# A change to a kernel

A Trainium2 kernel in Tile for eight cores. Each change is traced through the code before it is run; then its result is given, and at the end why.

## The inputs

From the reference program:

~~~python
kernel_name = 'mk_seq_postln_d1_jaxref_r4_d491ce'
~~~

The reference program's inputs, by name, type and shape, before any split over the cores:

~~~text
L0_attn_x: bfloat16 [2, 2048, 256]
L0_attn_Wq_w: bfloat16 [256, 256]
L0_attn_Wq_b: bfloat16 [256]
L0_attn_Wk_w: bfloat16 [256, 256]
L0_attn_Wk_b: bfloat16 [256]
L0_attn_Wv_w: bfloat16 [256, 256]
L0_attn_Wv_b: bfloat16 [256]
L0_attn_convq_w: bfloat16 [256, 256, 3]
L0_attn_convq_b: bfloat16 [256]
L0_attn_convk_w: bfloat16 [256, 256, 3]
L0_attn_convk_b: bfloat16 [256]
L0_attn_qproj_w: bfloat16 [256, 512]
L0_attn_qproj_b: bfloat16 [256]
L0_attn_kproj_w: bfloat16 [256, 512]
L0_attn_kproj_b: bfloat16 [256]
L0_attn_tau1_w: bfloat16 [512, 1, 3]
L0_attn_tau1_b: bfloat16 [512]
L0_attn_tau2_w: bfloat16 [16, 512, 1]
L0_attn_tau2_b: bfloat16 [16]
L0_attn_del1_w: bfloat16 [512, 1, 3]
L0_attn_del1_b: bfloat16 [512]
L0_attn_del2_w: bfloat16 [16, 512, 1]
L0_attn_del2_b: bfloat16 [16]
L0_attn_out_w: bfloat16 [256, 256]
L0_attn_out_b: bfloat16 [256]
L0_ffn_weight: bfloat16 [256, 256]
L0_ffn_bias: bfloat16 [256]
L0_ffn_delta_w: bfloat16 [256, 8]
L0_ffn_delta_act: bfloat16 [1]
~~~

## The kernel

This version passes the check below. Parts that the changes do not touch are left out, as marked.

~~~python
from concourse import mybir
import concourse.bass as bass
f32 = mybir.dt.float32
bf16 = mybir.dt.bfloat16
i32 = mybir.dt.int32
ACT = mybir.ActivationFunctionType
ALU = mybir.AluOpType
AX = mybir.AxisListType
L, D = 2048, 256
GROUPS = [list(range(8))]
UQ = 256
NU = 16
# ... lines 13 to 23 left out
def kernel(tc, ins, outs):
    nc = tc.nc
    I = {k.replace("L0_attn_", "").replace("L0_ffn_", "f_"): v for k, v in ins.items()}
# ... lines 27 to 29 left out
    a_ = nc.snap(pid // 4)
    g_ = nc.snap(pid % 4)
    dr = nc.dram_tensor("gates", [8, 32, 512], bf16)
    with tc.tile_pool(name="sb", bufs=1) as sb, tc.tile_pool(
        name="wk", bufs=2
    ) as wk, tc.tile_pool(name="ps", bufs=1, space=bass.MemoryType.PSUM) as ps:
        def psA(shape, dt=f32):
            return ps.tile(shape, dt, name="psA", tag="A", bufs=2)
        def psB(shape, dt=f32):
            return ps.tile(shape, dt, name="psB", tag="B", bufs=3)
        def psO(shape, dt=f32):
            return ps.tile(shape, dt, name="psO", tag="O", bufs=1)
        wd = sb.tile([128, 2, 2, 6], bf16, name="wd")
        for k, n in enumerate(("tau1_w", "del1_w")):
            (nc.sync, nc.scalar)[k].dma_start(
                out=wd[:, k], in_=I[n].rearrange("(cc p par) one j -> p cc (par one j)", cc=2, p=128)
            )
        x_sb = sb.tile([128, 16, 256], bf16, name="x_sb")
        for q, e in enumerate((nc.sync, nc.scalar, nc.sync, nc.scalar)):
            e.dma_start(
                out=x_sb[:, 4 * q : 4 * q + 4, :],
                in_=x[0, 512 * q : 512 * q + 512, :].rearrange("(n p) c -> p n c", p=128),
# ... lines 52 to 59 stand in the diff
                out=C_sb[n][:], in_=I["conv%s_w" % n].rearrange("(oc p) i j -> p oc (i j)", p=128)
            )
        for n in ("k", "q"):
            W_sb[n] = sb.tile([128, 2, 256], bf16, name="W_" + n)
            nc.sync.dma_start(
                out=W_sb[n][:], in_=I["W%s_w" % n].rearrange("(ic p) c -> p ic c", p=128)
# ... lines 66 to 77 stand in the diff
                out=b1[:, 4 * k : 4 * k + 4].rearrange("p (cc par) -> p cc par", cc=2),
                in_=I[n].rearrange("(cc p par) -> p cc par", cc=2, p=128),
            )
        Wt2 = sb.tile([32, 512], bf16, name="Wt2")
        nc.gpsimd.dma_start(out=Wt2[0:16, :], in_=I["tau2_w"].rearrange("h c one -> h (c one)"))
        nc.gpsimd.dma_start(out=Wt2[16:32, :], in_=I["del2_w"].rearrange("h c one -> h (c one)"))
        b2 = sb.tile([32, 1], bf16, name="b2")
        nc.gpsimd.dma_start(out=b2[0:16, :], in_=I["tau2_b"].rearrange("(h one) -> h one", one=1))
        nc.gpsimd.dma_start(out=b2[16:32, :], in_=I["del2_b"].rearrange("(h one) -> h one", one=1))
# ... lines 87 to 129 left out
        with tc.manual_schedule(engines={E.PE, E.Activation, E.DVE, E.Pool}):
            warm = psO([128, 512])
            def dummies(n, t, first=True):
                for _ in range(n):
                    nc.tensor.matmul(
                        t[:, 256:512], lhsT=zero[:, 0:128], rhs=zero[:, 0:256],
                        start=first, stop=True, skip_group_check=True,
                    )
            gdum = sb.tile([1, 1], bf16, name="gdum")
            nc.scalar.activation(gdum[:], zero[0:1, 0:1], ACT.Gelu)
            dummies(14, warm)
            xT = sb.tile([128, 2, 2052], bf16, name="xT")
            nc.vector.memset(xT[:, :, 0:2], 0.0)
            nc.vector.memset(xT[:, :, 2050:2052], 0.0)
            QX = sb.tile([128, 2, 2048], bf16, name="QX")
            KX = sb.tile([128, 2, 2048], bf16, name="KX")
# ... lines 146 to 152 stand in the diff
                nc.vector.memset(cb[n][:], 0.0)
            for b in (32, 96):
                nc.vector.memset(cb["q"][b : b + 16], 1.0)
                nc.vector.memset(cb["q"][b : b + 1], 0.0)
# ... lines 157 to 167 stand in the diff
                    for cc in range(2):
                        nc.tensor.transpose(
                            pt[:, cc, 128 * n : 128 * n + 128],
                            x_sb[:, 4 * g4 + n, 128 * cc : 128 * cc + 128],
                            ident[:],
# ... lines 173 to 182 stand in the diff
            nc.vector.tensor_copy(b1f[:], b1[:])
# ... lines 184 to 190 stand in the diff
                    nc.tensor.matmul(
                        pd[:], lhsT=dg[:, 3 * i + j, :], rhs=xo[:, (i // 2) % 2, j : j + 512],
                        start=(j == 0), stop=(j == 2),
                    )
                return pd
            def conv_ew(i, e):
                acc = sb.tile([128, 512], f32, name="acc%d" % i)
                cc = (i // 2) % 2
                e.tensor_scalar(acc[:], xo[:, cc, 0:512], wdf[:, 3 * i : 3 * i + 1], None, op0=ALU.mult)
                for j in (1, 2):
                    e.scalar_tensor_tensor(
                        acc[:], xo[:, cc, j : j + 512], wdf[:, 3 * i + j : 3 * i + j + 1], acc[:],
                        op0=ALU.mult, op1=ALU.add,
                    )
                return acc
            def gelu(i, t):
                nc.scalar.activation(gl[:, i, :], t[:], ACT.Gelu, bias=b1f[:, i : i + 1])
# ... lines 208 to 239 stand in the diff
                pb_ = psB([128, 2, 3, 64])
                for qk, n in enumerate(("q", "k")):
                    hs = slice(64 * qk, 64 * qk + 64)
                    for j in range(3):
                        for oc in range(2):
                            nc.tensor.matmul(
                                pb_[:, qk, j, :],
                                lhsT=C_sb[n][:, oc, ic * 384 + j : ic * 384 + 384 : 3],
                                rhs=PT[:, 2 + oc, hs],
# ... lines 249 to 258 left out
            def foldA(cc):
                pa_ = psB([128, 2, 192])
                for qk, n in enumerate(("q", "k")):
                    k = 0
                    for ic in range(2):
                        for bt in (Bh, Bl):
                            nc.tensor.matmul(
                                pa_[:, qk, :], lhsT=W_sb[n][:, ic, 128 * cc : 128 * cc + 128],
                                rhs=bt[:, ic, qk].rearrange("p j h -> p (j h)"),
                                start=(k == 0), stop=(k == 3),
                            )
                            k += 1
                nc.vector.tensor_copy(Ah[:, cc].rearrange("p a j h -> p a (j h)"), pa_[:])
                nc.vector.tensor_tensor(
# ... lines 273 to 305 stand in the diff
                bt_, pbias = bqk[n]
                pbz = psB([128, 4])
                for j in range(3):
                    k = 0
                    for ic in range(2):
                        for bt in (Bh, Bl):
                            for half in range(2):
                                nc.tensor.matmul(
                                    pbz[64 * half : 64 * half + 64, j : j + 1], lhsT=bt[:, ic, qk, j, :],
                                    rhs=bt_[:, 0, ic : ic + 1], start=(k == 0), stop=(k == 3),
                                )
                            k += 1
                for oc in range(2):
                    for half in range(2):
                        nc.tensor.matmul(
                            pbz[64 * half : 64 * half + 64, 3:4], lhsT=PT[:, 2 + oc, 64 * qk : 64 * qk + 64],
                            rhs=bt_[:, 1, oc : oc + 1], start=(oc == 0), stop=(oc == 1),
                        )
                bc = sb.tile([128, 5], f32, name="bc_" + n)
                nc.vector.tensor_copy(bc[:, 0:4], pbz[:])
                nc.vector.tensor_copy(bc[:, 4:5], pbias[:])
# ... lines 327 to 373 stand in the diff
                    src = pk[half][:] if pool == "B" else pk[:, half]
                    if half == half_ev:
# ... lines 376 to 432 stand in the diff
                    nc.tensor.transpose(pt[:, cc, :], Wv_sb[:, 128 * cc : 128 * cc + 128], ident[0:64, 0:64])
                nc.scalar.copy(WvT[:], pt[:])
            def vproj(hf):
                pv = psB([128, 8, 64])
                for n in range(8):
                    for cc in range(2):
                        t0 = 2 + 128 * (8 * hf + n)
                        nc.tensor.matmul(
                            pv[:, n, :], lhsT=xT[:, cc, t0 : t0 + 128], rhs=WvT[:, cc, :],
                            start=(cc == 0), stop=(cc == 1),
                        )
# ... lines 444 to 463 stand in the diff
                for oc in range(2):
                    nc.tensor.transpose(pt[:, oc, :], ow_sb[:, oc, 128 * ch : 128 * ch + 128], ident[:])
                nc.scalar.copy(owT[:, ch, :].rearrange("p (a b) -> p a b", a=2), pt[:])
            obf = sb.tile([128, 256], f32, name="obf")
            xres = sb.tile([128, 4, 256], f32, name="xres")
            def resid():
                pob = psB([128, 256])
                for r in range(2):
                    nc.tensor.matmul(
                        pob[:], lhsT=bv_sb[:, r : r + 1].to_broadcast([128, 128]), rhs=owT[:, r, :],
# ... lines 474 to 481 left out
            rscb = sb.tile([128, 17], f32, name="rscb")
            wmul = sb.tile([128, 16], f32, name="wmul")
            fwf = sb.tile([128, 512], f32, name="fwf")
            def scales():
                nc.scalar.activation(sca[:, 0:16].rearrange("p (a b) -> p a b", a=2), dw_sb[:], ACT.Tanh, scale=4.0)
                nc.scalar.activation(sca[:, 16:17], da_sb[:], ACT.Tanh, scale=4.0)
                nc.scalar.activation(scb[:], sca[:], ACT.Exp, scale=0.34657359027997264)
                nc.scalar.activation(rscb[:], sca[:], ACT.Exp, scale=-0.34657359027997264)
                nc.gpsimd.tensor_scalar(wmul[:], scb[:, 0:16], scb[:, 16:17], None, op0=ALU.mult)
                nc.gpsimd.tensor_copy(fwf[:], fw_sb[:].rearrange("p a b -> p (a b)"))
            def quantise(dst, src, nb, inv_extra, mul_extra, e, sfx):
                am = wk.tile([128, nb], f32, name="am" + sfx)
# ... lines 494 to 519 stand in the diff
                )
                e.tensor_scalar(mg[:], mg[:], 1.0, 6291456.0, op0=ALU.max, op1=ALU.mult)
                e.tensor_tensor(xs[:], xs[:], mg[:], op=ALU.add)
                e.tensor_tensor(xs[:], xs[:], mg[:], op=ALU.subtract)
                e.tensor_tensor(
                    dst.rearrange("p (b k) -> p b k", k=32), xs[:].rearrange("p (b k) -> p b k", k=32),
                    pw[:].unsqueeze(2).to_broadcast([128, nb, 32]), op=ALU.mult,
                )
            fwq = sb.tile([128, 2, 256], bf16, name="fwq")
            fwT = sb.tile([128, 2, 256], bf16, name="fwT")
            wq = quantise(
                fwq[:].rearrange("p a b -> p (a b)"), fwf[:], 16, rscb[:, 0:16], wmul[:], nc.gpsimd, "w"
            )
            def fwt(dc):
                pt = psB([128, 2, 128], bf16)
                for oc in range(2):
                    nc.tensor.transpose(pt[:, oc, :], fwq[:, oc, 128 * dc : 128 * dc + 128], ident[:])
# ... lines 537 to 546 stand in the diff
                b = 64 * hh
                tl = psA([128, 1024])
                for c in range(2):
                    k0 = 1024 * kh + 512 * c
                    nc.tensor.matmul(
# ... lines 552 to 560 stand in the diff
            def mpath(u):
                qs, p = divmod(u, 2)
                q0 = UQ * qs
                mn = mneg[u % 2]
                pm = psB([128, 256])
                for qt in range(2):
                    nc.tensor.matmul(
                        pm[:, 128 * qt : 128 * qt + 128], lhsT=mn[:, qt, :], rhs=ident[:], start=True, stop=True
                    )
                for hh in range(2):
# ... lines 571 to 599 stand in the diff
                if s == 0:
                    Osb["ps", u] = psO([128, UQ])
                po = Osb["ps", u][:]
                for c in range(2):
                    for kk in range(2):
                        for hh in range(2):
                            kt = 4 * s + 2 * c + kk
                            q4 = 2 * hh + kk
                            nc.tensor.matmul(
                                po[32 * q4 : 32 * q4 + 32, :], lhsT=VX[:, kt, 2 * p + hh, :],
                                rhs=Pt[j, c, hh][:, kk, :], start=(kt < 2), stop=(kt >= 14),
                                skip_group_check=True,
                            )
                if s == 3:
                    ob = wk.tile([128, UQ], bf16, name="Osb", bufs=3)
                    nc.scalar.copy(ob[:], po)
                    Osb["sb", u] = ob
            snd = {}
            def norm(u):
# ... lines 619 to 630 left out
                nc.vector.tensor_tensor(
                    snd[qb][:, 2 * h : 2 * h + 2, 32 * p : 32 * p + 32].rearrange("q t (h d) -> q t h d", h=2),
                    pn[:, :, 0:32].rearrange("q t (h d) -> q t h d", h=2),
                    rl[:].unsqueeze(3).to_broadcast([128, 2, 2, 16]), op=ALU.mult,
                )
                if p == 1:
                    (nc.vector if u == 15 else nc.gpsimd).tensor_copy(
                        snd[qb][:, 4 + 2 * h : 4 + 2 * h + 2, :], snd[qb][:, 2 * h : 2 * h + 2, :]
                    )
# ... lines 640 to 645 stand in the diff
                nc.gpsimd.tensor_scalar(rs[:], ag[:, 1:2], 1e-5, None, op0=ALU.add)
                nc.gpsimd.tensor_tensor(rs[:], rs[:], mhalf[:], op=ALU.pow)
                return ag, rs
            def post(qb):
                e = nc.vector if qb == 3 else nc.gpsimd
                rc = wk.tile([128, 8, 64], bf16, name="rc")
# ... lines 652 to 655 left out
                    )
                    c_.wait_inc(rv, inc, acquire=[rc[:]])
                own = wk.tile([128, 256], bf16, name="own")
# ... lines 659 to 698 stand in the diff
                with tc.collective(replica_groups=GROUPS, shared_outs=[ev[:]], sems=1) as c_:
                    (rv,) = c_.sems
# ... lines 701 to 707 left out
            todo = {}
            def at(step, f, *args):
                todo.setdefault(step, []).append((f, args))
            def chain(step, gen):
# ... lines 712 to 764 stand in the diff
~~~

## The check

Each version is built for the chip and then run in the instruction-level simulator with its race detector on. The run must end, and the outputs must be finite and agree with the reference within bounds. A version can fail by a data race, a semaphore race, a deadlock, NaN or inf, wrong values, a read of memory that it has not written, or a refusal by the build. The simulator fills memory that was never written with NaN and refuses most reads of bytes that still belong to an earlier tile. Tile gives a tile its slot at its first write; tiles of one tag take their slots in the order in which the code first writes them, while other ready work may be reordered; a deadlock over slots is found when the kernel is built.

## Change 1, to the kernel above

~~~diff
--- before.py
+++ after.py
@@ -52,8 +52,6 @@
             )
         C_sb, W_sb = {}, {}
         P_sb = sb.tile([128, 512], bf16, name="P_sb")
-        nc.scalar.dma_start(out=P_sb[64:128, :], in_=I["kproj_w"][:, :])
-        nc.scalar.dma_start(out=P_sb[0:64, :], in_=I["qproj_w"][:, :])
         for n, e in (("k", nc.sync), ("q", nc.scalar)):
             C_sb[n] = sb.tile([128, 2, 768], bf16, name="C_" + n)
             e.dma_start(
@@ -66,12 +64,14 @@
             )
         ident = sb.tile([128, 128], bf16, name="ident")
         zero = sb.tile([128, 512], bf16, name="zero")
+        nc.vector.memset(ident[:], 1.0)
         nc.vector.memset(zero[:], 0.0)
-        nc.vector.memset(ident[:], 1.0)
         nc.gpsimd.affine_select(
             out=ident[:], in_=ident[:], compare_op=ALU.is_equal, fill=0.0, base=0,
             pattern=[[-1, 128]], channel_multiplier=1,
         )
+        nc.gpsimd.dma_start(out=P_sb[64:128, :], in_=I["kproj_w"][:, :])
+        nc.gpsimd.dma_start(out=P_sb[0:64, :], in_=I["qproj_w"][:, :])
         b1 = sb.tile([128, 8], bf16, name="b1")
         for k, n in enumerate(("tau1_b", "del1_b")):
             nc.gpsimd.dma_start(
@@ -146,7 +146,7 @@
             scl = sb.tile([32, 1], f32, name="scl")
             nc.vector.memset(scl[:], 0.5)
             nc.vector.memset(scl[0:16, :], 0.125)
-            W2T = sb.tile([128, 8, 32], bf16, name="W2T")
+            W2T = sb.tile([128, 8, 128], bf16, name="W2T")
             nc.vector.memset(W2T[:], 0.0)
             cb = {n: sb.tile([128, 1], f32, name="cb_" + n) for n in "qk"}
             for n in "qk":
@@ -157,11 +157,35 @@
                 nc.vector.memset(cb["k"][b : b + 1], 1.0)
             sel = sb.tile([128, 4, 2, 2, 128], bf16, name="sel")
             nc.gpsimd.memset(sel[:], 0.0)
+            selD = sb.tile([128, 2, 128], bf16, name="selD")
+            nc.gpsimd.memset(selD[:], 0.0)
+            dl = sb.tile([128, 2, 512], bf16, name="dl")
+            nc.gpsimd.memset(dl[:], 0.0)
+            mneg = [sb.tile([128, 2, 128], bf16, name="mneg%d" % i) for i in range(2)]
+            for t in mneg:
+                nc.gpsimd.memset(t[:], 0.0)
+            mhalf = sb.tile([128, 1], f32, name="mhalf")
+            nc.gpsimd.memset(mhalf[:], -0.5)
+            selN = sb.tile([128, 34], bf16, name="selN")
+            nc.gpsimd.memset(selN[:], 0.0)
+            VX = sb.tile([128, 16, 4, 32], bf16, name="VX")
+            nc.gpsimd.memset(VX[:], 1.0)
+            for q4 in range(4):
+                hh = q4 // 2
+                rows = slice(32 * q4, 32 * q4 + 32)
+                for c0, w, off in ((16 * hh, 16, 0), (32 + hh, 1, 16)):
+                    nc.gpsimd.affine_select(
+                        out=selN[rows, c0 : c0 + w], in_=selN[rows, c0 : c0 + w],
+                        compare_op=ALU.not_equal, fill=1.0, base=-off,
+                        pattern=[[-1, w]], channel_multiplier=1,
+                    )
             dg = sb.tile([128, 18, 128], bf16, name="dg")
             wdf = sb.tile([128, 24], f32, name="wdf")
             nc.vector.tensor_copy(wdf[:], wd[:].rearrange("p a b c -> p (a b c)"))
-            for i in range(18):
-                nc.vector.tensor_scalar(dg[:, i, :], ident[:], wdf[:, i : i + 1], None, op0=ALU.mult)
+            def diag(i0, i1):
+                for i in range(i0, i1):
+                    nc.vector.tensor_scalar(dg[:, i, :], ident[:], wdf[:, i : i + 1], None, op0=ALU.mult)
+            diag(0, 9)
             for g4 in range(4):
                 pt = psB([128, 2, 512], bf16)
                 for n in range(4):
@@ -173,10 +197,11 @@
                         )
                 dst = xT[:, :, 2 + 512 * g4 : 2 + 512 * g4 + 512]
                 dummies(2, warm)
-                if g4 != 1:
+                if g4 % 2:
                     nc.scalar.copy(dst, pt[:])
                 else:
                     nc.vector.tensor_copy(dst, pt[:])
+                    diag(9 if g4 == 0 else 14, 14 if g4 == 0 else 18)
             xo = sb.tile([128, 2, 514], bf16, name="xo")
             nc.vector.tensor_copy(xo[:], xT[:, :, bass.ds(g_ * 512 + 1, 514)])
             b1f = sb.tile([128, 8], f32, name="b1f")
@@ -184,7 +209,7 @@
             b2h = sb.tile([32, 1], f32, name="b2h")
             nc.vector.tensor_scalar(b2h[:], b2[:], 0.5, None, op0=ALU.mult)
             gl = sb.tile([128, 8, 512], bf16, name="gl")
-            pg = psO([32, 512])
+            pg = psO([128, 512])
             def conv_pe(i):
                 pd = psA([128, 512])
                 for j in range(3):
@@ -208,32 +233,19 @@
             def w2(i, first, last):
                 nc.tensor.matmul(pg[:], lhsT=W2T[:, i, :], rhs=gl[:, i, :], start=first, stop=last)
             c6 = conv_ew(6, nc.vector)
-            pt = psB([128, 4, 32], bf16)
+            PT = sb.tile([128, 4, 128], bf16, name="PT")
+            ptP = psB([128, 4, 128], bf16)
+            for k in range(4):
+                nc.tensor.transpose(ptP[:, k, :], P_sb[:, 128 * k : 128 * k + 128], ident[:])
+            ptW = psB([128, 4, 32], bf16)
             for i in range(4):
                 cc, par = i // 2, i % 2
                 nc.tensor.transpose(
-                    pt[:, i, :], Wt2[:, cc * 256 + par : cc * 256 + 256 : 2], ident[0:32, 0:32]
-                )
-            nc.vector.tensor_copy(W2T[:, 0:4, 0:16], pt[:, :, 0:16])
-            nc.vector.tensor_copy(W2T[:, 4:8, 16:32], pt[:, :, 16:32])
-            PT = sb.tile([128, 4, 128], bf16, name="PT")
-            pt = psB([128, 4, 128], bf16)
-            for k in range(4):
-                nc.tensor.transpose(pt[:, k, :], P_sb[:, 128 * k : 128 * k + 128], ident[:])
-            c7 = conv_ew(7, nc.vector)
-            nc.vector.tensor_copy(PT[:], pt[:])
-            gelu(0, conv_pe(0))
-            gelu(1, conv_pe(1))
-            gelu(2, conv_pe(2))
-            w2(0, True, False)
-            gelu(3, conv_pe(3))
-            gelu(6, c6)
-            w2(1, False, False)
-            gelu(4, conv_pe(4))
-            w2(2, False, False)
-            gelu(5, conv_pe(5))
-            w2(3, False, False)
-            gelu(7, c7)
+                    ptW[:, i, :], Wt2[:, cc * 256 + par : cc * 256 + 256 : 2], ident[0:32, 0:32]
+                )
+            nc.scalar.copy(PT[:], ptP[:])
+            nc.scalar.copy(W2T[:, 0:4, 0:16], ptW[:, :, 0:16])
+            nc.scalar.copy(W2T[:, 4:8, 16:32], ptW[:, :, 16:32])
             Bh = sb.tile([128, 2, 2, 3, 64], bf16, name="Bh")
             Bl = sb.tile([128, 2, 2, 3, 64], bf16, name="Bl")
             def foldB(ic):
@@ -273,33 +285,56 @@
                     Al[:, cc].rearrange("p a j h -> p a (j h)"), pa_[:],
                     Ah[:, cc].rearrange("p a j h -> p a (j h)"), op=ALU.subtract,
                 )
+            gelu(0, conv_pe(0))
+            gelu(1, conv_pe(1))
             foldB(0)
-            for i in (6, 4, 5, 7):
-                w2(i, False, i == 7)
+            c7 = conv_ew(7, nc.vector)
+            gelu(2, conv_pe(2))
+            gelu(3, conv_pe(3))
             foldB(1)
-            foldA(0)
-            foldA(1)
+            gelu(6, c6)
+            gelu(4, conv_pe(4))
+            gelu(5, conv_pe(5))
+            gelu(7, c7)
+            for k, i in enumerate((0, 1, 2, 3, 6, 4, 5, 7)):
+                w2(i, k == 0, k == 7)
             tg = sb.tile([32, 512], f32, name="tg")
-            nc.scalar.activation(tg[:], pg[:], ACT.Tanh, bias=b2h[:], scale=0.5)
+            nc.scalar.activation(tg[:], pg[0:32, :], ACT.Tanh, bias=b2h[:], scale=0.5)
             td = sb.tile([32, 512], bf16, name="td")
             nc.vector.tensor_scalar(td[:], tg[:], scl[:], scl[:], op0=ALU.mult, op1=ALU.add)
             with tc.collective(replica_groups=GROUPS, shared_outs=[dr[:]], sems=1) as cc_:
                 (recv,) = cc_.sems
                 inc = cc_.remote_dma_broadcast_einops(dr[:], td[:], remote_sem=recv, repeat="R p f -> S R p f")
                 cc_.wait_inc(recv, inc, acquire=[dr[:]])
-            tb = sb.tile([128, 2, 512], bf16, name="tb")
-            for pair in range(2):
+            tb = sb.tile([128, 4, 256], bf16, name="tb")
+            def tbload(c, half, e):
+                src = dr[bass.ds(a_ * 4 + c, 1), bass.ds(g_ * 4, 4), 256 * half : 256 * half + 256]
+                e.dma_start(
+                    out=tb[64 * half : 64 * half + 64, c, :],
+                    in_=src.rearrange("one h t -> (one h) t").unsqueeze(1).to_broadcast([4, 16, 256]),
+                )
+            for half, e in ((0, nc.sync), (1, nc.gpsimd)):
+                tbload(0, half, e)
+                src = dr.rearrange("(a pr hf) h t -> a hf pr h t", a=2, hf=2)[
+                    bass.ds(a_, 1), half, :, bass.ds(g_ * 4 + 16, 4), :
+                ]
+                e.dma_start(
+                    out=dl[64 * half : 64 * half + 4], in_=src.rearrange("one pr h t -> (one h) pr t")
+                )
+            for c in range(1, 4):
                 for half in range(2):
-                    src = dr[bass.ds(a_ * 4 + (2 * pair + half), 1), bass.ds(g_ * 4, 4), :]
-                    (nc.sync, nc.gpsimd)[half].dma_start(
-                        out=tb[64 * half : 64 * half + 64, pair, :],
-                        in_=src.rearrange("one h t -> (one h) t").unsqueeze(1).to_broadcast([4, 16, 512]),
-                    )
+                    tbload(c, half, nc.sync)
+            foldA(0)
+            foldA(1)
             for s, r0 in ((2, 0), (2, 16), (3, 48), (0, 0), (0, 48), (1, 16)):
                 nc.vector.tensor_copy(
                     sel[:, s].rearrange("q a p (hh r) -> q (a p) hh r", hh=2)[:, :, :, r0 : r0 + 16],
                     ident[:].rearrange("q (ap hh d) -> q ap hh d", hh=2, d=16),
                 )
+            nc.vector.tensor_tensor(
+                selD[:].rearrange("q p (hh r) -> q (p hh) r", hh=2)[:, :, 33], ident[:, 0:4], ident[:, 64:68],
+                op=ALU.add,
+            )
             btot, bed = {}, {}
             def biases(n):
                 qk = "qk".index(n)
@@ -327,47 +362,48 @@
                 tot = sb.tile([128, 1], f32, name="btot_" + n)
                 nc.vector.tensor_reduce(tot[:], bc[:], axis=AX.X, op=ALU.add)
                 btot[n], bed[n] = tot, bc
-            hi = {n: sb.tile([128, 2, 512], bf16, name="hi_" + n) for n in "qk"}
-            lo = {n: sb.tile([128, 2, 512], bf16, name="lo_" + n) for n in "qk"}
-            qp = sb.tile([128, 2, 512], f32, name="qp")
-            def project(n, pair, ccs=(0, 1), pp=None):
+            hi = {"k": sb.tile([128, 2, 512], bf16, name="hi_k"), "q": sb.tile([128, 4, 256], bf16, name="hi_q")}
+            lo = {"k": sb.tile([128, 2, 512], bf16, name="lo_k"), "q": sb.tile([128, 4, 256], bf16, name="lo_q")}
+            qp = sb.tile([128, 4, 256], f32, name="qp")
+            qf = sb.tile([128, 4, 256], f32, name="qf")
+            def project(n, c):
                 qk = "qk".index(n)
-                if pp is None:
-                    pp = psB([128, 512])
-                k = 6 * ccs[0]
-                for cc in ccs:
+                w = 512 if n == "k" else 256
+                pp = psB([128, w])
+                k = 0
+                for cc in range(2):
                     for at in (Ah, Al):
                         for j in range(3):
                             for half in range(2):
-                                t0 = 512 * (2 * pair + half) + j + 1
+                                t0 = 2 * w * c + w * half + j + 1
                                 nc.tensor.matmul(
                                     pp[64 * half : 64 * half + 64, :], lhsT=at[:, cc, qk, j, :],
-                                    rhs=xT[:, cc, t0 : t0 + 512], start=(k == 0), stop=(k == 11),
+                                    rhs=xT[:, cc, t0 : t0 + w], start=(k == 0), stop=(k == 11),
                                 )
                             k += 1
-                return pp
-            def edge(n, pair, pp):
-                if pair == 0:
+                        yield pp
+                if c == 0:
                     nc.vector.tensor_tensor(pp[0:64, 0:1], pp[0:64, 0:1], bed[n][0:64, 0:1], op=ALU.subtract)
+                elif c == (1 if n == "k" else 3):
+                    nc.vector.tensor_tensor(
+                        pp[64:128, w - 1 : w], pp[64:128, w - 1 : w], bed[n][64:128, 2:3], op=ALU.subtract
+                    )
+                if n == "k":
+                    nc.scalar.activation(hi["k"][:, c], pp[:], ACT.Identity, bias=btot["k"][:])
+                    nc.vector.scalar_tensor_tensor(
+                        lo["k"][:, c], pp[:], btot["k"][:], hi["k"][:, c], op0=ALU.add, op1=ALU.subtract
+                    )
                 else:
-                    nc.vector.tensor_tensor(
-                        pp[64:128, 511:512], pp[64:128, 511:512], bed[n][64:128, 2:3], op=ALU.subtract
-                    )
-            def kpieces(pair, pp):
-                edge("k", pair, pp)
-                nc.scalar.activation(hi["k"][:, pair], pp[:], ACT.Identity, bias=btot["k"][:])
-                nc.vector.scalar_tensor_tensor(
-                    lo["k"][:, pair], pp[:], btot["k"][:], hi["k"][:, pair], op0=ALU.add, op1=ALU.subtract
-                )
+                    nc.scalar.activation(qp[:, c], pp[:], ACT.Identity, bias=btot["q"][:])
             def krep(pair, p, pool, half_ev):
                 pk = [psB([128, 512]) for _ in range(2)] if pool == "B" else psA([128, 2, 512])
-                for m, t in enumerate((hi, lo)):
+                for m, (w, t) in enumerate(((sel[:, 2, :, p, :], hi["k"]), (sel[:, 3, :, p, :], lo["k"]), (None, dl))):
                     for half in range(2):
                         hb = slice(64 * half, 64 * half + 64)
                         nc.tensor.matmul(
                             pk[half][:] if pool == "B" else pk[:, half],
-                            lhsT=sel[hb, 2 + m, half, p, :], rhs=t["k"][hb, pair],
-                            start=(m == 0), stop=(m == 1),
+                            lhsT=selD[hb, p, :] if w is None else w[hb, half, :], rhs=t[hb, pair],
+                            start=(m == 0), stop=(m == 2),
                         )
                 for half in range(2):
                     dst = KX[:, p, 1024 * pair + 512 * half : 1024 * pair + 512 * half + 512]
@@ -376,57 +412,36 @@
                         nc.vector.tensor_scalar(dst, src, cb["k"][:], None, op0=ALU.add)
                     else:
                         nc.scalar.activation(dst, src, ACT.Identity, bias=cb["k"][:])
-            def kdelta(pair):
-                for p in range(2):
-                    for hh in range(2):
-                        src = dr[bass.ds(a_ * 4 + 2 * pair, 2), bass.ds(g_ * 4 + (16 + 2 * p + hh), 1), :]
-                        (nc.sync, nc.gpsimd)[p if pair == 0 else 0].dma_start(
-                            out=KX[64 * hh + 33 : 64 * hh + 34, p, 1024 * pair : 1024 * pair + 1024],
-                            in_=src.rearrange("r one t -> one r t"),
-                        )
-            qf = sb.tile([128, 2, 512], f32, name="qf")
-            def qsplit(pair, ch, e):
-                cs = slice(256 * ch, 256 * ch + 256)
-                e.tensor_tensor(qf[:, pair, cs], qp[:, pair, cs], tb[:, pair, cs], op=ALU.mult)
-                nc.scalar.copy(hi["q"][:, pair, cs], qf[:, pair, cs])
-                e.tensor_tensor(lo["q"][:, pair, cs], qf[:, pair, cs], hi["q"][:, pair, cs], op=ALU.subtract)
-            def qrep(pair, ch):
-                cs = slice(256 * ch, 256 * ch + 256)
+            def qsplit(c, e):
+                e.tensor_tensor(qf[:, c], qp[:, c], tb[:, c], op=ALU.mult)
+                nc.scalar.copy(hi["q"][:, c], qf[:, c])
+                e.tensor_tensor(lo["q"][:, c], qf[:, c], hi["q"][:, c], op=ALU.subtract)
+            def qrep(c):
                 for p in range(2):
                     pq = psB([128, 2, 256])
                     for half in range(2):
                         for m, t in enumerate((hi, lo)):
                             nc.tensor.matmul(
-                                pq[:, half], lhsT=sel[:, m, half, p, :], rhs=t["q"][:, pair, cs],
+                                pq[:, half], lhsT=sel[:, m, half, p, :], rhs=t["q"][:, c],
                                 start=(m == 0), stop=(m == 1),
                             )
-                    dst = QX[:, p, 1024 * pair : 1024 * pair + 1024].rearrange("q (a b) -> q a b", a=2)[:, :, cs]
-                    nc.scalar.activation(dst, pq[:], ACT.Identity, bias=cb["q"][:])
-            pk0 = project("k", 0)
+                    nc.scalar.activation(
+                        QX[:, p, 512 * c : 512 * c + 512].rearrange("q (a b) -> q a b", a=2), pq[:],
+                        ACT.Identity, bias=cb["q"][:],
+                    )
+            def drain(g):
+                for _ in g:
+                    pass
             biases("k")
-            kpieces(0, pk0)
-            pq0 = project("q", 0)
+            biases("q")
+            drain(project("k", 0))
+            drain(project("q", 0))
             krep(0, 0, "A", 1)
             krep(0, 1, "A", 1)
-            kdelta(0)
-            biases("q")
-            edge("q", 0, pq0)
-            nc.scalar.activation(qp[:, 0], pq0[:], ACT.Identity, bias=btot["q"][:])
-            pk1 = project("k", 1, (0,))
-            qsplit(0, 0, nc.vector)
-            qrep(0, 0)
-            project("k", 1, (1,), pk1)
+            qsplit(0, nc.vector)
+            qrep(0)
             late_loads()
-            mneg = [sb.tile([128, 2, 128], bf16, name="mneg%d" % i) for i in range(2)]
-            for t in mneg:
-                nc.gpsimd.memset(t[:], 0.0)
-            VX = sb.tile([128, 16, 4, 32], bf16, name="VX")
-            nc.gpsimd.memset(VX[:], 1.0)
             WvT = sb.tile([128, 2, 64], bf16, name="WvT")
-            mhalf = sb.tile([128, 1], f32, name="mhalf")
-            nc.gpsimd.memset(mhalf[:], -0.5)
-            selN = sb.tile([128, 34], bf16, name="selN")
-            nc.gpsimd.memset(selN[:], 0.0)
             def wvt():
                 pt = psB([128, 2, 64], bf16)
                 for cc in range(2):
@@ -444,20 +459,6 @@
                 nc.scalar.copy(
                     VX[:, 8 * hf : 8 * hf + 8, :, 0:16], pv[:].rearrange("p n (h d) -> p n h d", h=4)
                 )
-            def q1():
-                pq1 = project("q", 1)
-                edge("q", 1, pq1)
-                nc.scalar.activation(qp[:, 1], pq1[:], ACT.Identity, bias=btot["q"][:])
-            def selectors():
-                for q4 in range(4):
-                    hh = q4 // 2
-                    rows = slice(32 * q4, 32 * q4 + 32)
-                    for c0, w, off in ((16 * hh, 16, 0), (32 + hh, 1, 16)):
-                        nc.gpsimd.affine_select(
-                            out=selN[rows, c0 : c0 + w], in_=selN[rows, c0 : c0 + w],
-                            compare_op=ALU.not_equal, fill=1.0, base=-off,
-                            pattern=[[-1, w]], channel_multiplier=1,
-                        )
             owT = sb.tile([128, 2, 256], bf16, name="owT")
             def owt(ch):
                 pt = psB([128, 2, 128], bf16)
@@ -494,26 +495,29 @@
                 s3 = src.rearrange("p (b k) -> p b k", k=32)
                 nc.vector.tensor_reduce(am[:], s3, axis=AX.X, op=ALU.max, apply_absolute_value=True)
                 e.tensor_scalar(am[:], am[:], 1e-30, None, op0=ALU.max)
+                yield 2
                 pw = wk.tile([128, nb], f32, name="pw" + sfx)
                 nc.vector.tensor_scalar(
                     pw[:].bitcast(i32), am[:].bitcast(i32), 0x7F800000, None, op0=ALU.bitwise_and
                 )
+                yield 1
                 iv = wk.tile([128, nb], f32, name="iv" + sfx)
                 nc.vector.reciprocal(iv[:], pw[:])
                 if len(inv_extra.shape) == 2 and inv_extra.shape[1] == 1:
                     e.tensor_scalar(iv[:], iv[:], inv_extra, 4.0, op0=ALU.mult, op1=ALU.mult)
                 else:
-                    nc.vector.scalar_tensor_tensor(iv[:], iv[:], 4.0, inv_extra, op0=ALU.mult, op1=ALU.mult)
-                if mul_extra is not None:
-                    e.tensor_tensor(pw[:], pw[:], mul_extra, op=ALU.mult)
-                e.tensor_scalar(pw[:], pw[:], 0.25, None, op0=ALU.mult)
+                    e.tensor_tensor(iv[:], iv[:], inv_extra, op=ALU.mult)
+                    e.tensor_scalar(iv[:], iv[:], 4.0, None, op0=ALU.mult)
                 xs = wk.tile([128, nb * 32], f32, name="xs" + sfx)
                 e.tensor_tensor(
                     xs[:].rearrange("p (b k) -> p b k", k=32), s3,
                     iv[:].unsqueeze(2).to_broadcast([128, nb, 32]), op=ALU.mult,
                 )
                 e.tensor_scalar(xs[:], xs[:], 6.0, -6.0, op0=ALU.min, op1=ALU.max)
-                yield
+                if mul_extra is not None:
+                    e.tensor_tensor(pw[:], pw[:], mul_extra, op=ALU.mult)
+                e.tensor_scalar(pw[:], pw[:], 0.25, None, op0=ALU.mult)
+                yield 4
                 mg = wk.tile([128, nb * 32], f32, name="mg" + sfx)
                 nc.vector.tensor_scalar(
                     mg[:].bitcast(i32), xs[:].bitcast(i32), 0x7F800000, None, op0=ALU.bitwise_and
@@ -537,10 +541,9 @@
                 nc.scalar.copy(fwT[:, dc, :].rearrange("p (a b) -> p a b", a=2), pt[:])
             Osb = {}
             def SA(i, hh):
-                u, s = divmod(i, 4)
+                u, qt, kh = order[i]
                 qs, p = divmod(u, 2)
-                qt, kh = divmod(s, 2) if u else (s % 2, s // 2)
-                if s == 0 and hh == 0:
+                if ("mx", u) not in Osb:
                     Osb["mx", u] = wk.tile([128, 2, 2, 2], f32, name="mx", bufs=3)
                 mx = Osb["mx", u]
                 q0 = UQ * qs + 128 * qt
@@ -552,9 +555,8 @@
                         tl[:, 512 * c : 512 * c + 512], lhsT=QX[b : b + 64, p, q0 : q0 + 128],
                         rhs=KX[b : b + 64, p, k0 : k0 + 512], start=True, stop=True,
                     )
-                    yield
                 nc.vector.tensor_reduce(mx[:, qt, hh, kh : kh + 1], tl[:], axis=AX.X, op=ALU.max)
-                if s == 3 and hh == 1:
+                if i == final[u] and hh == 1:
                     nc.vector.tensor_reduce(
                         mneg[u % 2][:, :, 32:128:64], mx[:], axis=AX.X, op=ALU.max, negate=True
                     )
@@ -571,29 +573,24 @@
                     r = 64 * hh + 32
                     nc.scalar.copy(QX[r : r + 1, p, q0 : q0 + UQ], pm[r : r + 1, :])
             Pt = {}
-            def SB(j, hh):
+            def SB(j, hhs):
                 u, s = divmod(j, 4)
                 qs, p = divmod(u, 2)
                 q0 = UQ * qs
-                b = 64 * hh
                 for c in range(2):
-                    tl = psB([128, 2, UQ])
+                    tl = {hh: psB([128, 2, UQ]) for hh in hhs}
                     for kk in range(2):
                         kt = 4 * s + 2 * c + kk
-                        nc.tensor.matmul(
-                            tl[:, kk, :], lhsT=KX[b : b + 64, p, 128 * kt : 128 * kt + 128],
-                            rhs=QX[b : b + 64, p, q0 : q0 + UQ], start=True, stop=True,
-                        )
-                    pt_ = wk.tile([128, 2, UQ], bf16, name="Pt", bufs=12)
-                    nc.scalar.activation(pt_[:], tl[:], ACT.Exp)
-                    Pt[j, c, hh] = pt_
-                    yield
-            def both(i, j, hh):
-                a = SA(i, hh) if i < 64 else iter(())
-                b = SB(j, 1 - hh) if 0 <= j < 64 else iter(())
-                for _ in range(3):
-                    next(a, None)
-                    next(b, None)
+                        for hh in hhs:
+                            b = 64 * hh
+                            nc.tensor.matmul(
+                                tl[hh][:, kk, :], lhsT=KX[b : b + 64, p, 128 * kt : 128 * kt + 128],
+                                rhs=QX[b : b + 64, p, q0 : q0 + UQ], start=True, stop=True,
+                            )
+                    for hh in hhs:
+                        pt_ = wk.tile([128, 2, UQ], bf16, name="Pt", bufs=16)
+                        nc.scalar.activation(pt_[:], tl[hh][:], ACT.Exp)
+                        Pt[j, c, hh] = pt_
             def PV(j):
                 u, s = divmod(j, 4)
                 qs, p = divmod(u, 2)
@@ -640,6 +637,7 @@
             def ln_stats(y, sfx):
                 st = wk.tile([128, 6], f32, name="st" + sfx)
                 nc.vector.bn_stats(st[:], y)
+                yield 1
                 ag = wk.tile([128, 2], f32, name="ag" + sfx)
                 nc.vector.bn_aggr(ag[:], st[:])
                 rs = wk.tile([128, 1], f32, name="rs" + sfx)
@@ -659,40 +657,41 @@
                 e.tensor_copy(
                     own[:].rearrange("p (r c) -> p r c", r=4), rc[:, bass.ds(a_ * 4, 4), :]
                 )
-                yield 3
+                yield 6
                 pt_ = psB([128, 2, 128], bf16)
                 for ch in range(2):
                     nc.tensor.transpose(pt_[:, ch, :], own[:, 128 * ch : 128 * ch + 128], ident[:])
                 oT = wk.tile([128, 2, 128], bf16, name="oT")
                 nc.scalar.copy(oT[:], pt_[:])
-                yield 1
+                yield 2
                 ph = psB([128, 256])
                 for ch in range(2):
                     nc.tensor.matmul(ph[:], lhsT=oT[:, ch, :], rhs=owT[:, ch, :], start=(ch == 0), stop=(ch == 1))
                 y = wk.tile([128, 256], f32, name="y")
                 nc.vector.tensor_tensor(y[:], ph[:], xres[:, qb], op=ALU.add)
-                ag, rs = ln_stats(y[:], "a")
+                yield 1
+                ag, rs = yield from ln_stats(y[:], "a")
                 y1 = wk.tile([128, 256], f32, name="y1")
                 e.tensor_scalar(y1[:], y[:], ag[:, 0:1], rs[:], op0=ALU.subtract, op1=ALU.mult)
-                yield 2
+                yield 4
                 xq = wk.tile([128, 256], bf16, name="xq")
-                for _ in quantise(xq[:], y1[:], 8, rscb[:, 16:17], None, e, "a"):
-                    yield 2
+                yield from quantise(xq[:], y1[:], 8, rscb[:, 16:17], None, e, "a")
                 yb = wk.tile([128, 256], f32, name="yb")
                 nc.gpsimd.tensor_tensor(yb[:], y1[:], fb_sb[:], op=ALU.add)
-                yield 3
+                yield 6
                 pt_ = psB([128, 2, 128], bf16)
                 for dc in range(2):
                     nc.tensor.transpose(pt_[:, dc, :], xq[:, 128 * dc : 128 * dc + 128], ident[:])
                 xqT = wk.tile([128, 2, 128], bf16, name="xqT")
                 nc.scalar.copy(xqT[:], pt_[:])
-                yield 1
+                yield 2
                 pz = psB([128, 256])
                 for dc in range(2):
                     nc.tensor.matmul(pz[:], lhsT=xqT[:, dc, :], rhs=fwT[:, dc, :], start=(dc == 0), stop=(dc == 1))
                 z = wk.tile([128, 256], f32, name="z")
                 nc.vector.tensor_tensor(z[:], pz[:], yb[:], op=ALU.add)
-                ag, rs = ln_stats(z[:], "b")
+                yield 1
+                ag, rs = yield from ln_stats(z[:], "b")
                 zo = wk.tile([128, 256], bf16, name="zo")
                 e.tensor_scalar(zo[:], z[:], ag[:, 0:1], rs[:], op0=ALU.subtract, op1=ALU.mult)
                 ev = wk.tile([128, 8, 256], bf16, name="ev")
@@ -712,53 +711,72 @@
                 n = next(gen, None)
                 if n is not None:
                     at(step + n, chain, step + n, gen)
-            def k1a():
-                kpieces(1, pk1)
-            def k1b(p):
-                krep(1, p, "B", -1)
-                if p == 1:
-                    kdelta(1)
-            at(0, k1a)
-            at(0, qsplit, 0, 1, nc.gpsimd)
-            at(1, k1b, 0)
-            at(1, k1b, 1)
-            at(2, wvt)
-            at(2, qrep, 0, 1)
-            at(3, vproj, 0)
-            at(3, vproj, 1)
-            at(4, selectors)
-            at(4, q1)
-            at(5, qsplit, 1, 0, nc.gpsimd)
-            at(7, qrep, 1, 0)
-            at(9, qsplit, 1, 1, nc.gpsimd)
-            at(11, qrep, 1, 1)
-            at(12, owt, 0)
-            at(13, owt, 1)
-            at(14, resid)
-            at(15, scales)
-            at(16, next, wq, None)
-            at(18, next, wq, None)
-            at(22, fwt, 0)
-            at(23, fwt, 1)
-            LAG = 5
-            last = 64 + LAG + 1
-            i = 0
-            while i <= last or any(k >= i for k in todo):
-                j = i - LAG
-                both(i, j, 0)
-                if i % 4 == 0 and 4 <= i <= 64:
-                    mpath(i // 4 - 1)
-                if 0 <= j - 1 < 64:
-                    PV(j - 1)
-                    if (j - 1) % 4 == 3:
-                        at(i, norm, (j - 1) // 4)
-                    if (j - 1) % 16 == 15:
-                        at(i, lambda s, q: chain(s, post(q)), i, (j - 1) // 16)
-                elif i < 64:
-                    if i == 0:
-                        warm = psO([128, 512])
-                    dummies(6, warm)
-                both(i, j, 1)
-                for f, args in todo.pop(i, []):
+            order = [(u, qt, kh) for kh in range(2) for u in range(2) for qt in range(2)]
+            order += [(u, qt, kh) for u in range(2, NU) for qt in range(2) for kh in range(2)]
+            final = {u: max(i for i, o in enumerate(order) if o[0] == u) for u in range(NU)}
+            k1 = project("k", 1)
+            q1 = project("q", 1)
+            q2 = project("q", 2)
+            q3 = project("q", 3)
+            for h in range(4):
+                at(h, next, k1, None)
+            at(4, next, k1, None)
+            at(4, krep, 1, 0, "B", -1)
+            at(5, krep, 1, 1, "B", -1)
+            at(8, wvt)
+            at(9, vproj, 0)
+            at(10, vproj, 1)
+            for n, (c, g) in enumerate(((1, q1), (2, q2), (3, q3))):
+                h0 = 14 + 14 * n
+                for k in range(5):
+                    at(h0 + k // 2, next, g, None)
+                at(h0 + 6, qsplit, c, nc.gpsimd)
+                at(h0 + 10, qrep, c)
+            at(60, owt, 0)
+            at(61, owt, 1)
+            at(63, resid)
+            at(65, scales)
+            at(67, chain, 67, wq)
+            at(82, fwt, 0)
+            at(83, fwt, 1)
+            nb = 0
+            pv = 0
+            h = 0
+            extra = {30, 44}
+            warm = psO([128, 512])
+            while pv < 64 or any(k >= h for k in todo):
+                i, hh = divmod(h, 2)
+                if i < 64:
+                    SA(i, hh)
+                if h >= 2 * 64 and nb < 128:
+                    if nb % 2:
+                        SB(nb // 2, (0,))
+                        nb += 1
+                    else:
+                        SB(nb // 2, (0, 1))
+                        nb += 2
+                else:
+                    for _ in range(3 if h in extra else 1):
+                        if nb < 128 and h >= 2 * final[nb // 8] + 4:
+                            SB(nb // 2, (1 - nb % 2,))
+                            nb += 1
+                if nb == 0 and i < 64:
+                    dummies(3, warm)
+                if hh == 0:
+                    for u in range(NU):
+                        if h == 2 * final[u] + 2:
+                            mpath(u)
+                    while pv < 64 and pv < nb // 2:
+                        if ("done", pv) not in Osb:
+                            break
+                        PV(pv)
+                        if pv % 4 == 3:
+                            at(h + 1, norm, pv // 4)
+                        if pv % 16 == 15:
+                            at(h + 1, lambda s, q: chain(s, post(q)), h + 1, pv // 16)
+                        pv += 1
+                    for j in range(nb // 2):
+                        Osb["done", j] = True
+                for f, args in todo.pop(h, []):
                     f(*args)
-                i += 1
+                h += 1
~~~

### Trace

1. Hunks in order.
- P_sb loads move to the gpsimd queue; ident is memset before zero.
- W2T widens to [128,8,128].
- selD, dl, mneg, mhalf, selN and VX are set up early. dg is built by `diag` in three parts.
- xT evacuation splits by parity.
- pg becomes [128,512], tag O. PT and W2T are copied on ScalarE. conv, fold and w2 are reordered.
- tb, hi_q, lo_q, qp and qf become [128,4,256]. dl takes gate rows by DMA.
- `project` becomes a generator holding a tag B tile. krep gains a third matmul; kdelta goes.
- quantise and ln_stats yield numbers. SA follows `order`; SB takes a tuple; Pt bufs go 12 to 16. The main loop is rewritten over half steps h.

2. Setup. Are selectors written before use? ident is memset, then affine_select; P_sb is read only by the ptP transposes. W2T is fully memset, then columns 0:32 copied, so pg has 128 written rows with 32:128 zero; Tanh reads `pg[0:32, :]`. diag covers 0-9, 9-14 (g4=0) and 14-18 (g4=2), all 18, before conv_pe. ident, dg, W2T and PT therefore have complete writers ahead of their reads.

3. PSUM space. A: 2 × 4 KiB = 4 banks; B: 3; O: 1. That is 8, the bank count the Trainium skill states under "PSUM — Partial Sum Buffer". On tag O, the order is first warm, pg, second warm, then each `Osb["ps", u]`. The last use of each precedes the next first write in code. The second warm is written only for h=0..13 (nb==0). SBUF growth is about 8 KiB: Pt 4, dl 2, W2T 1.5, selD 0.5; small.

4. Delta path. Does dl replace kdelta's row? `dr.rearrange("(a pr hf) h t -> a hf pr h t", a=2, hf=2)` indexed `[ds(a_,1), half, :, ds(g_*4+16,4), :]` is [1,2,4,512], put into dl[64·half+h, pr, t]: token block 4a+2pr+half, head h. krep writes columns 1024·pair+512·half from dl[hb, pair]. selD[q, 2p+hh, 33] is 1 at q=k or 64+k with k=2p+hh, so output row 64hh+33 gets head 2p+hh. The old DMA targeted exactly that row.
The other 60 rows of each dl half are zero by memset. sel never writes column 33 (its runs start at 0, 16, 48), and cb["k"] is 0 there. Values come through intact; the accumulation is start at m=0, stop at m=2, one bank per half.

5. q layout. `t0 = 2*w*c + w*half + j + 1` with w=256 gives tokens 512c+256·half on partitions 64·half. tb[64·half.., c] loads dr[4a+c, heads, 256·half..], the same tokens. The edges are c=0 on the low half column 0, and c=3 on the high half column 255. qrep writes QX 512c+256·half. For k, w=512 restores the old arithmetic. gpsimd qsplit touches SBUF only.

6. Generators. project yields 4 times (2 cc × 2 at), so a fifth `next` finishes it. k1: h=0,1,2,3,4. q1: h=14,14,15,15,16; q2 from 28, q3 from 42. Each is drained.
Does a held pp starve tag B? While q1 is open, h=15 and 16 run SB with one hh (two tiles in turn) and mpath(1) one tile. With pp holding one slot of three, two still rotate, each freed by an ACT evacuation that depends on nothing later. Slots are taken from a free pool, so a later tile need not take pp's own slot. k1 has no tag B neighbour until h=4, after it finishes. SB with (0,1) takes two slots at once but starts at h=128, after all projections.

7. QX/KX readiness. krep(1,0) and krep(1,1) run at h=4 and 5; the first kh=1 tile is i=4, h=8. qrep(1) at 24 against u=4 at h=32; qrep(2) at 38 against 64; qrep(3) at 52 against 96. Each write precedes its readers.

8. Max path. final[0]=5, final[1]=7, else 4u+3. mneg is written at h=2·final+1, mpath runs at 2·final+2, SB, in the guarded branch, at 2·final+4 or later. u=0: 11, 12, 14. u=2: 23, 24, 26, so mneg[0] is reused only after mpath(0).
Does the unguarded branch at h≥128 beat mpath(15)? nb is h−13 before 30, h−11 to 43, then h−9; the limit 8u+10 is met exactly for u≥5. After h=127, nb=118. At h=128 SB(59,(0,1)) is u=14, then mpath(15) runs; h=129 gives SB(60). It does not. The even 118 also keeps pairs whole.

9. Pt slots. PV at even h handles jobs done at h−2. At h=44: nb=35, pv=14, 7 halves × 2 = 14 tiles. At h=130: nb=124, pv=58, 8 halves, 16 tiles. At h=132: nb=128, pv=60, again 16. Exactly the 16 buffers, so no Exp waits on a later PV.

10. VX and Osb. vproj runs at 9 and 10; PV(0), needing done at an even h with nb≥2, comes at 18. Each Osb PSUM tile is evacuated by `nc.scalar.copy(ob[:], po)` before the next unit's PV. norm runs one half step later.

11. Tail generators. `ag, rs = yield from ln_stats(...)` receives the returned pair. wq: scales at 65, chain at 67, 69, 70, 74; fwt at 82. iv multiplied by inv_extra then 4.0 differs only in order by a power of two. post lasts 31 half steps and starts about 47, 77, 109, 135, so at most two overlap, matching bufs=2. post(1)'s exchange starts at 77 and post(0)'s last collective at 78, in the same order on every core. Each send precedes its own wait, as far as printed; lines 652-655 and 701-707 are left out.

12. First collective. krep on PE now waits for dl, hence for dr; td is sent earlier in code on every core and depends on no later PE work. dl's memset precedes its DMA on overlapping bytes, an edge Tile tracks.

13. Weighing. No fault was found. The riskiest items are the tag B tile held across h=14..16, closed by two remaining slots and the fifth `next`, and Pt at exactly 16, closed by `bufs=16`. The forecast is a pass, with residual doubt over slot handling in the build.

Verdict before the run: it passes the check (chance of passing: 82 in 100).

### Result

The version read memory that it had not written, or went out of bounds.

~~~text
concourse.bass_interp.WorkerFailure: Worker process crashed during simulation: 1 (exit code 1), 2 (exit code 1), 3 (exit code 1), 4 (exit code 1), 5 (exit code 1), 6 (exit code 1), 7 (exit code 1), 8 (exit code 1)
Worker 1 raised RuntimeError: Attempt to read data for sbuf tensor owT_673 (id: 74) accessed memory that's uninitialized
(The other workers' errors are in this exception's `raised`, and on stderr.)
~~~

## Trying a fix

Worker 1 reports a read of `owT` before any write; the message is cut to that worker. From the printed counts, `nb` reaches 32 at h=43, job 15 is marked done at h=44, and `PV(15)` runs at h=46, so `post(0)` starts at 47. Its yields 6 and 2 put the `ph` matmul over `owT` at 55, but `at(60, owt, 0)` and `at(61, owt, 1)` write it later. The same slip recurs: `xres` is read at 55, with `resid` at 63; `rscb` at 64, with `scales` at 65; `fwT` at 76, with `fwt` at 82 and 83. A repair must place every writer ahead of its first reader. Moving these calls after the q3 projection closes at 44 suffices and leaves the exchanges where they are.

~~~diff
--- before.py
+++ after.py
@@ -733,11 +733,11 @@
                 at(h0 + 6, qsplit, c, nc.gpsimd)
                 at(h0 + 10, qrep, c)
-            at(60, owt, 0)
-            at(61, owt, 1)
-            at(63, resid)
-            at(65, scales)
-            at(67, chain, 67, wq)
-            at(82, fwt, 0)
-            at(83, fwt, 1)
+            at(46, owt, 0)
+            at(47, owt, 1)
+            at(49, resid)
+            at(51, scales)
+            at(53, chain, 53, wq)
+            at(68, fwt, 0)
+            at(69, fwt, 1)
             nb = 0
             pv = 0
~~~

`owT` and `xres` are now written by 49 against 55, `rscb` at 51 against 64, and `fwT` by 69 against 76; `wq` advances at 53, 55, 56 and 60, before `fwt`. No buffers are added, and no projection holds a tag B slot after 44. The remaining risk is the left-out loads, collectives and `norm`, and a race that the first stop hid. These weigh less than the plain ordering fault. Chance of passing: 80 in 100.

The patched version passed the check.

The run confirms that the new table builds and passes; it does not single out any one of the seven moved lines, and the patched version was not run on a chip. The patch cures the fault, since the producers really come first. It gives up the change's later placement of these calls: `owt` and `resid` now stand at 46, 47 and 49, around `qsplit(3)` at 48, and `scales` and the start of `wq` stand at 51 and 53, around `qrep(3)` at 52. Starting `post(0)` later would be another place to mend.

## Why change 1 failed

The rule that decides the case comes from the code and the check: a tile must be written before a matmul like `ph` multiplies it, and the dependencies that Tile itself adds order a read only behind a write that stands earlier in code order. Here none did. A chip, not run, would multiply leftover SBUF bytes into block 0's output, because the code issues the read first.

In the kernel before the change, `owt` stood at steps 12 and 13, while `post(0)` started at 21 and read `owT` at 25.

The trace in hindsight. Step 11 went wrong. It lists "scales at 65, chain at 67, 69, 70, 74; fwt at 82" and then "post lasts 31 half steps and starts about 47". Both are correct recounts, yet they were never compared. It took for granted that the once-only producers came before the first consumer. Adding the printed yields to 47 gives 53, 55, 56, 57, 61, 63, 64, 68, 74, 76, 77 and 78, to be held against the table.

Step 7 made exactly this comparison for QX and KX, but no step made it for the tiles that `post` reads. Step 2 covered writers only for the setup tiles. Step 13 therefore named slots as the riskiest items when the riskiest was the `at(...)` table.

Other deciding recounts hold: `nb` in step 8, the 16 `Pt` tiles in step 9 and the generator trips in step 6. The patched version passed with all of them unchanged.

To carry over. When a change rewrites a hand-written step table or its step unit, work out the step of each consumer from the generator's yields and compare it with the step of the producer of every tile it reads, starting with the first block.
